# Decoder tail: the last output tile's drain and store divided between engines, and the tensor engine's per-tile waits trimmed

A Trainium2 kernel in raw Bass, reviewed for correctness before it was run.

## The reference

~~~python
import numpy as np
import jax
import jax.numpy as jnp
def _softmax(x, axis=-1):
    return jax.nn.softmax(x, axis=axis)
def _gelu(x):
    return jax.nn.gelu(x, approximate=True)
def _silu(x):
    return jax.nn.silu(x)
def _sigmoid(x):
    return jax.nn.sigmoid(x)
def _layernorm(x, axis=-1, eps=1e-05):
    m = jnp.mean(x, axis=axis, keepdims=True)
    v = jnp.var(x, axis=axis, keepdims=True)
    return (x - m) / jnp.sqrt(v + eps)
def _scatter_add(tgt, idx, src, axis=0):
    return tgt.at[idx].add(src)
def _segment_sum(src, seg, n):
    return jax.ops.segment_sum(src, seg, n)
kernel_name = 'mk_rec_standalone_d1_rec_r8_7edb0b'
def setup_inputs(seed: int=0):
    np.random.seed(seed)
    _w = jnp.asarray
    def _rec_inputs():
        import jax
        import jax.numpy as jnp
        _rk = jax.random.key(seed)
        r_x = -0.000520686 + 1.00062 * jax.random.normal(jax.random.fold_in(_rk, 1), (512, 2, 1024), jnp.float32)
        return r_x
    r_x = _rec_inputs()
    def _L0_rec_setup():
        import jax, jax.numpy as jnp
        import numpy as np
        B, L, D, F = (1024, 2, 1024, 4096)
        key = jax.random.key(seed)
        k1, k2, k3 = jax.random.split(key, 3)
        scale = 1.0 / np.sqrt(D)
        x = jax.random.normal(k1, (B, L, D), dtype=jnp.float32)
        W_enc = jax.random.normal(k2, (L, D, F), dtype=jnp.float32) * scale
        b_enc = jnp.zeros((F,), dtype=jnp.float32)
        W_dec = jax.random.normal(k3, (L, F, D), dtype=jnp.float32) * scale
        b_dec = jnp.zeros((L, D), dtype=jnp.float32)
        return {'x': x, 'W_enc': W_enc, 'b_enc': b_enc, 'W_dec': W_dec, 'b_dec': b_dec}
    _L0_rec_all = _L0_rec_setup()
    _L0_rec_in = {k: v for k, v in _L0_rec_all.items() if k in ('W_enc', 'b_enc', 'W_dec', 'b_dec')}
    del _L0_rec_all
    return {'r_x': r_x, 'L0_rec_W_enc': _L0_rec_in['W_enc'], 'L0_rec_b_enc': _L0_rec_in['b_enc'], 'L0_rec_W_dec': _L0_rec_in['W_dec'], 'L0_rec_b_dec': _L0_rec_in['b_dec']}
def reference(r_x, L0_rec_W_enc, L0_rec_b_enc, L0_rec_W_dec, L0_rec_b_dec):
    import jax
    import jax.numpy as jnp
    def _L0_rec_ref(x, W_enc, b_enc, W_dec, b_dec):
        import jax, jax.numpy as jnp
        import numpy as np
        B, L, D, F = (1024, 2, 1024, 4096)
        f = jax.nn.relu(jnp.einsum('bld,ldf->bf', x, W_enc) + b_enc)
        x_hat = jnp.einsum('bf,lfd->bld', f, W_dec) + b_dec
        return x_hat
    y = _L0_rec_ref(r_x, L0_rec_W_enc, L0_rec_b_enc, L0_rec_W_dec, L0_rec_b_dec)
    return y
_drawn_inputs = setup_inputs
def setup_inputs(seed=0):
    import zlib
    import numpy as np
    out = dict(_drawn_inputs(seed))
    spreads = {'L0_rec_b_enc': (0.0, 0.1), 'L0_rec_b_dec': (0.0, 0.1)}
    factors = {}
    for name, (base, spread) in spreads.items():
        noise = np.random.default_rng([zlib.crc32(name.encode()), seed]).standard_normal(out[name].shape)
        drawn = base * np.exp(spread * noise) if base else spread * noise
        out[name] = jnp.asarray(drawn.astype(out[name].dtype))
    for name, factor in factors.items():
        out[name] = (out[name] * factor).astype(out[name].dtype)
    return out
~~~

## The kernel before

This version passed the check below.

~~~python
from contextlib import ExitStack
import concourse.bass as bass
from concourse import mybir
def autoencoder_kernel(nc, xT, w_enc, b_enc, w_dec, b_dec, outT):
    F32 = mybir.dt.float32
    F32R = mybir.dt.float32r
    ACT = mybir.ActivationFunctionType
    ALU = mybir.AluOpType
    P = 128
    K, B = xT.shape
    LAYERS, F, D = w_dec.shape
    BANKS = 8
    W = BANKS * P
    ENC_K, DEC_K = K // P, F // P
    ENC_PASSES, DEC_PASSES = F // W, LAYERS * D // W
    assert D == W and B == 512
    SPLIT = 4
    RAW = 8
    AHEAD = SPLIT - 1
    assert ENC_K % RAW == 0 and DEC_K % RAW == 0 and RAW % SPLIT == 0
    PIECES = 4
    PIECE = W // PIECES
    WARM = 8
    ENC_ROUNDS, DEC_ROUNDS = ENC_K // RAW, DEC_K // RAW
    DEC_FIRST = ENC_PASSES * ENC_ROUNDS
    w_enc = w_enc.rearrange("l d f -> (l d) f")
    with ExitStack() as ctx:
        def sbuf(name, shape, dt=F32):
            return ctx.enter_context(nc.sbuf_tensor(name, shape, dt))
        def sem(name):
            return ctx.enter_context(nc.semaphore(name))
        x_sb = sbuf("x_sb", [P, ENC_K, B])
        f_sb = sbuf("f_sb", [P, DEC_K, B])
        w_raw = sbuf("w_raw", [P, RAW, W])
        w_hi = sbuf("w_hi", [P, SPLIT, W], F32R)
        w_lo = sbuf("w_lo", [P, SPLIT, W], F32R)
        v_hi = sbuf("v_hi", [P, SPLIT, B], F32R)
        v_lo = sbuf("v_lo", [P, SPLIT, B], F32R)
        out_sb = sbuf("out_sb", [P, BANKS, B])
        zeros = sbuf("zeros", [P, B], mybir.dt.bfloat16)
        b_enc_sb = sbuf("b_enc_sb", [P, DEC_K])
        b_dec_sb = sbuf("b_dec_sb", [P, DEC_PASSES * BANKS])
        sums = ctx.enter_context(nc.psum_tensor("sums", [P, BANKS, B], F32))
        w_loaded = [sem(f"w_loaded{s}") for s in range(RAW)]
        x_loaded = [sem(f"x_loaded{j}") for j in range(ENC_K)]
        bias_loaded = sem("bias_loaded")
        piece_loaded = [sem(f"piece_loaded{q}") for q in range(PIECES - 1)]
        hi_begun = sem("hi_begun")
        hi_helped = sem("hi_helped")
        lo_begun = sem("lo_begun")
        zeros_set = sem("zeros_set")
        hi_done = sem("hi_done")
        lo_done = sem("lo_done")
        tile_multiplied = sem("tile_multiplied")
        bank_drained = sem("bank_drained")
        stored = [sem(f"stored{m}") for m in range(BANKS)]
        block = ctx.enter_context(nc.Block())
        @block.sync
        def _(sp):
            def load_w(src, rounds, j):
                if type(rounds) is not int or rounds * RAW + j >= RAW:
                    sp.wait_ge(lo_done, rounds * RAW + (j - RAW + 1))
                sp.dma_start(w_raw[:, j % RAW, :], src).then_inc(w_loaded[j % RAW], 16)
            def store(h):
                for m in range(BANKS):
                    sp.wait_ge(bank_drained, (ENC_PASSES + h) * BANKS + m + 1)
                    row = (h * BANKS + m) * P
                    sp.dma_start(outT[row:row + P, :], out_sb[:, m, :]).then_inc(stored[m], 16)
            for j in range(ENC_K):
                sp.dma_start(x_sb[:, j, :], xT[j * P:(j + 1) * P, :]).then_inc(x_loaded[j], 16)
                if j > 0:
                    load_w(w_enc[j * P:(j + 1) * P, 0:W], 0, j)
                else:
                    for q in range(PIECES):
                        cols = slice(q * PIECE, (q + 1) * PIECE)
                        sp.dma_start(w_raw[:, 0, cols], w_enc[0:P, cols]).then_inc(
                            piece_loaded[q] if q < PIECES - 1 else w_loaded[0], 16)
            sp.dma_start(b_enc_sb[:], b_enc).then_inc(bias_loaded, 16)
            sp.dma_start(b_dec_sb[:], b_dec).then_inc(bias_loaded, 16)
            with sp.Fori(1, ENC_PASSES) as g:
                for j in range(ENC_K):
                    load_w(w_enc[j * P:(j + 1) * P, bass.ds(g * W, W)], g * ENC_ROUNDS, j)
            for h in range(DEC_PASSES):
                first = DEC_FIRST + h * DEC_ROUNDS
                for j in range(RAW):
                    load_w(w_dec[h, j * P:(j + 1) * P, :], first, j)
                if h > 0:
                    store(h - 1)
                with sp.Fori(1, DEC_ROUNDS) as r:
                    for j in range(RAW):
                        load_w(w_dec[h, bass.ds(r * (RAW * P) + j * P, P), :], r + first, j)
            store(DEC_PASSES - 1)
            for m in range(BANKS):
                sp.wait_ge(stored[m], DEC_PASSES * 16)
        @block.scalar
        def _(act):
            def hi(v, rounds, j):
                act.wait_ge(w_loaded[j % RAW], (rounds + (j // RAW + 1)) * 16)
                if type(rounds) is not int or rounds * RAW + j >= SPLIT:
                    act.wait_ge(tile_multiplied, rounds * (RAW * BANKS) + (j + 1 - SPLIT) * BANKS)
                nc.scalar.copy(v_hi[:, j % SPLIT, :], v)
                nc.scalar.copy(w_hi[:, j % SPLIT, :], w_raw[:, j % RAW, :]).then_inc(hi_done, 1)
            def hi_x(rounds, j):
                act.wait_ge(x_loaded[j], 16)
                hi(x_sb[:, j, :], rounds, j)
            def drain_encoder(g, rounds):
                act.wait_ge(bias_loaded, 32)
                for m in range(BANKS):
                    act.wait_ge(tile_multiplied, rounds * (RAW * BANKS) + (m + 1 - BANKS))
                    tile = g * BANKS + m
                    nc.scalar.activation(f_sb[:, bass.ds(tile, 1), :], sums[:, m:m + 1, :], ACT.Relu,
                                         bias=b_enc_sb[:, bass.ds(tile, 1)]).then_inc(bank_drained, 1)
            def drain_decoder(h):
                rounds = DEC_FIRST + (h + 1) * DEC_ROUNDS
                for m in range(BANKS):
                    act.wait_ge(tile_multiplied, rounds * (RAW * BANKS) + (m + 1 - BANKS))
                    if h > 0:
                        act.wait_ge(stored[m], h * 16)
                    tile = h * BANKS + m
                    nc.scalar.activation(out_sb[:, m, :], sums[:, m, :], ACT.Identity,
                                         bias=b_dec_sb[:, tile:tile + 1]).then_inc(bank_drained, 1)
            act.wait_ge(x_loaded[0], 16)
            nc.scalar.copy(v_hi[:, 0, 0:B // 2], x_sb[:, 0, 0:B // 2]).then_inc(hi_begun, 1)
            for q in range(1, PIECES):
                cols = slice(q * PIECE, (q + 1) * PIECE)
                act.wait_ge(piece_loaded[q] if q < PIECES - 1 else w_loaded[0], 16)
                nc.scalar.copy(w_hi[:, 0, cols], w_raw[:, 0, cols]).then_inc(
                    hi_begun if q < PIECES - 1 else hi_done, 1)
            for j in range(1, SPLIT):
                hi_x(0, j)
            with act.Fori(0, ENC_PASSES - 1) as g:
                for j in range(SPLIT, ENC_K):
                    hi_x(g * ENC_ROUNDS, j)
                for j in range(AHEAD):
                    hi_x((g + 1) * ENC_ROUNDS, j)
                drain_encoder(g, (g + 1) * ENC_ROUNDS)
                hi_x((g + 1) * ENC_ROUNDS, AHEAD)
            for j in range(SPLIT, ENC_K):
                hi_x((ENC_PASSES - 1) * ENC_ROUNDS, j)
            act.wait_ge(bank_drained, (ENC_PASSES - 1) * BANKS)
            for j in range(AHEAD):
                hi(f_sb[:, j, :], DEC_FIRST, j)
            drain_encoder(ENC_PASSES - 1, DEC_FIRST)
            act.wait_ge(bank_drained, ENC_PASSES * BANKS)
            for h in range(DEC_PASSES):
                first = DEC_FIRST + h * DEC_ROUNDS
                for j in range(AHEAD, RAW):
                    hi(f_sb[:, j, :], first, j)
                with act.Fori(1, DEC_ROUNDS) as r:
                    for j in range(RAW):
                        hi(f_sb[:, bass.ds(r * RAW + j, 1), :], r + first, j)
                if h + 1 < DEC_PASSES:
                    for j in range(AHEAD):
                        hi(f_sb[:, j, :], first + DEC_ROUNDS, j)
                drain_decoder(h)
        @block.vector
        def _(dve):
            def lo(v, rounds, j):
                dve.wait_ge(hi_done, rounds * RAW + (j + 1))
                nc.vector.tensor_tensor(v_lo[:, j % SPLIT, :], v, v_hi[:, j % SPLIT, :].bitcast(F32),
                                        ALU.subtract)
                nc.vector.tensor_tensor(w_lo[:, j % SPLIT, :], w_raw[:, j % RAW, :],
                                        w_hi[:, j % SPLIT, :].bitcast(F32),
                                        ALU.subtract).then_inc(lo_done, 1)
            nc.vector.memset(zeros[:], 0.0).then_inc(zeros_set, 1)
            dve.wait_ge(piece_loaded[0], 16)
            nc.vector.tensor_copy(w_hi[:, 0, 0:PIECE], w_raw[:, 0, 0:PIECE]).then_inc(hi_helped, 1)
            dve.wait_ge(x_loaded[0], 16)
            nc.vector.tensor_copy(v_hi[:, 0, B // 2:], x_sb[:, 0, B // 2:]).then_inc(hi_helped, 1)
            dve.wait_ge(hi_begun, 1)
            dve.wait_ge(hi_helped, 2)
            nc.vector.tensor_tensor(v_lo[:, 0, :], x_sb[:, 0, :], v_hi[:, 0, :].bitcast(F32),
                                    ALU.subtract).then_inc(lo_begun, 1)
            for q in range(PIECES):
                cols = slice(q * PIECE, (q + 1) * PIECE)
                if 0 < q < PIECES - 1:
                    dve.wait_ge(hi_begun, q + 1)
                elif q == PIECES - 1:
                    dve.wait_ge(hi_done, 1)
                nc.vector.tensor_tensor(w_lo[:, 0, cols], w_raw[:, 0, cols], w_hi[:, 0, cols].bitcast(F32),
                                        ALU.subtract).then_inc(lo_begun if q < PIECES - 1 else lo_done, 1)
            for j in range(1, ENC_K):
                lo(x_sb[:, j, :], 0, j)
            with dve.Fori(1, ENC_PASSES) as g:
                for j in range(ENC_K):
                    lo(x_sb[:, j, :], g * ENC_ROUNDS, j)
            for h in range(DEC_PASSES):
                first = DEC_FIRST + h * DEC_ROUNDS
                with dve.Fori(0, DEC_ROUNDS) as r:
                    for j in range(RAW):
                        lo(f_sb[:, bass.ds(r * RAW + j, 1), :], r + first, j)
        @block.tensor
        def _(pe):
            def multiply(rounds, j, start=False, stop=False, drained=None):
                pe.wait_ge(hi_done, rounds * RAW + (j + 1))
                pe.wait_ge(lo_done, rounds * RAW + (j + 1))
                s = j % SPLIT
                for m in range(BANKS):
                    if drained is not None:
                        pe.wait_ge(bank_drained, drained + (m + 1))
                    cols = slice(m * P, (m + 1) * P)
                    out = sums[:, m, :]
                    nc.tensor.matmul(out, w_hi[:, s, cols], v_hi[:, s, :], start=start, stop=False)
                    nc.tensor.matmul(out, w_hi[:, s, cols], v_lo[:, s, :], start=False, stop=False)
                    nc.tensor.matmul(out, w_lo[:, s, cols], v_hi[:, s, :], start=False,
                                     stop=stop).then_inc(tile_multiplied, 1)
            pe.wait_ge(zeros_set, 1)
            for _ in range(WARM):
                nc.tensor.matmul(sums[:, BANKS - 1, :], zeros[:, 0:P], zeros[:], start=True, stop=True)
            for m in range(BANKS):
                q = m * P // PIECE
                if m == 0:
                    pe.wait_ge(hi_helped, 2)
                if q < PIECES - 1:
                    pe.wait_ge(hi_begun, q + 1)
                else:
                    pe.wait_ge(hi_done, 1)
                cols = slice(m * P, (m + 1) * P)
                out = sums[:, m, :]
                nc.tensor.matmul(out, w_hi[:, 0, cols], v_hi[:, 0, :], start=True, stop=False)
                if m == 0:
                    pe.wait_ge(lo_begun, 1)
                nc.tensor.matmul(out, w_hi[:, 0, cols], v_lo[:, 0, :], start=False, stop=False)
                if q < PIECES - 1:
                    pe.wait_ge(lo_begun, q + 2)
                else:
                    pe.wait_ge(lo_done, 1)
                nc.tensor.matmul(out, w_lo[:, 0, cols], v_hi[:, 0, :], start=False,
                                 stop=False).then_inc(tile_multiplied, 1)
            with pe.Fori(0, ENC_PASSES) as g:
                for j in range(1, ENC_K):
                    multiply(g * ENC_ROUNDS, j, stop=j == ENC_K - 1)
                multiply((g + 1) * ENC_ROUNDS, 0, start=True, drained=g * BANKS)
            for h in range(DEC_PASSES):
                first = DEC_FIRST + h * DEC_ROUNDS
                if h > 0:
                    multiply(first, 0, start=True, drained=(ENC_PASSES + h - 1) * BANKS)
                for j in range(1, RAW):
                    multiply(first, j)
                with pe.Fori(1, DEC_ROUNDS - 1) as r:
                    for j in range(RAW):
                        multiply(r + first, j)
                for j in range(RAW):
                    multiply(first + DEC_ROUNDS - 1, j, stop=j == RAW - 1)
def kernel(r_x, L0_rec_W_enc, L0_rec_b_enc, L0_rec_W_dec, L0_rec_b_dec):
    import numpy as np
    import concourse.bacc as bacc
    from concourse.bass_utils import run_bass_kernel_spmd
    x, w_enc, b_enc, w_dec, b_dec = (np.asarray(a) for a in (
        r_x, L0_rec_W_enc, L0_rec_b_enc, L0_rec_W_dec, L0_rec_b_dec))
    batch, layers, width = x.shape
    arrays = {
        "xT": np.ascontiguousarray(x.reshape(batch, layers * width).T),
        "w_enc": np.ascontiguousarray(w_enc),
        "b_enc": np.ascontiguousarray(b_enc.reshape(-1, 128).T),
        "w_dec": np.ascontiguousarray(w_dec),
        "b_dec": np.ascontiguousarray(b_dec.reshape(-1, 128).T),
    }
    nc = bacc.Bacc("TRN2", target_bir_lowering=False, num_devices=1)
    args = [nc.dram_tensor(name, a.shape, mybir.dt.from_np(a.dtype), kind="ExternalInput").ap()
            for name, a in arrays.items()]
    out = nc.dram_tensor("outT", (layers * width, batch), mybir.dt.float32, kind="ExternalOutput").ap()
    autoencoder_kernel(nc, *args, out)
    result = run_bass_kernel_spmd(nc, [arrays], core_ids=[0])
    outT = result.results[0]["outT"]
    return np.ascontiguousarray(outT.T).reshape(batch, layers, width)
~~~

## The change

The change shortens the end of the kernel, where one PSUM tile is left to add bias to and store after the last matmul. ScalarE drains the left 256 columns of the last tile while VectorE, idle by then, drains the right 256 with a `tensor_scalar` add. The two halves go out as separate DMAs from the SP and ACT queues. The tensor engine also drops its wait on `hi_done` in `multiply`, because `lo_done` already implies it.

~~~diff
--- before.py
+++ after.py
@@ -53,17 +53,19 @@
         lo_done = sem("lo_done")
         tile_multiplied = sem("tile_multiplied")
         bank_drained = sem("bank_drained")
         stored = [sem(f"stored{m}") for m in range(BANKS)]
+        right_drained = sem("right_drained")
+        right_stored = sem("right_stored")
         block = ctx.enter_context(nc.Block())
         @block.sync
         def _(sp):
             def load_w(src, rounds, j):
                 if type(rounds) is not int or rounds * RAW + j >= RAW:
                     sp.wait_ge(lo_done, rounds * RAW + (j - RAW + 1))
                 sp.dma_start(w_raw[:, j % RAW, :], src).then_inc(w_loaded[j % RAW], 16)
-            def store(h):
-                for m in range(BANKS):
+            def store(h, tiles=BANKS):
+                for m in range(tiles):
                     sp.wait_ge(bank_drained, (ENC_PASSES + h) * BANKS + m + 1)
                     row = (h * BANKS + m) * P
                     sp.dma_start(outT[row:row + P, :], out_sb[:, m, :]).then_inc(stored[m], 16)
             for j in range(ENC_K):
@@ -88,9 +90,12 @@
                     store(h - 1)
                 with sp.Fori(1, DEC_ROUNDS) as r:
                     for j in range(RAW):
                         load_w(w_dec[h, bass.ds(r * (RAW * P) + j * P, P), :], r + first, j)
-            store(DEC_PASSES - 1)
+            store(DEC_PASSES - 1, BANKS - 1)
+            sp.wait_ge(bank_drained, (ENC_PASSES + DEC_PASSES) * BANKS)
+            sp.dma_start(outT[outT.shape[0] - P:, 0:B // 2], out_sb[:, BANKS - 1, 0:B // 2]).then_inc(
+                stored[BANKS - 1], 16)
             for m in range(BANKS):
                 sp.wait_ge(stored[m], DEC_PASSES * 16)
         @block.scalar
         def _(act):
@@ -116,9 +121,10 @@
                     act.wait_ge(tile_multiplied, rounds * (RAW * BANKS) + (m + 1 - BANKS))
                     if h > 0:
                         act.wait_ge(stored[m], h * 16)
                     tile = h * BANKS + m
-                    nc.scalar.activation(out_sb[:, m, :], sums[:, m, :], ACT.Identity,
+                    cols = slice(0, B // 2 if tile == DEC_PASSES * BANKS - 1 else B)
+                    nc.scalar.activation(out_sb[:, m, cols], sums[:, m, cols], ACT.Identity,
                                          bias=b_dec_sb[:, tile:tile + 1]).then_inc(bank_drained, 1)
             act.wait_ge(x_loaded[0], 16)
             nc.scalar.copy(v_hi[:, 0, 0:B // 2], x_sb[:, 0, 0:B // 2]).then_inc(hi_begun, 1)
             for q in range(1, PIECES):
@@ -152,8 +158,12 @@
                 if h + 1 < DEC_PASSES:
                     for j in range(AHEAD):
                         hi(f_sb[:, j, :], first + DEC_ROUNDS, j)
                 drain_decoder(h)
+            act.wait_ge(right_drained, 1)
+            act.dma_start(outT[outT.shape[0] - P:, B // 2:], out_sb[:, BANKS - 1, B // 2:]).then_inc(
+                right_stored, 16)
+            act.wait_ge(right_stored, 16)
         @block.vector
         def _(dve):
             def lo(v, rounds, j):
                 dve.wait_ge(hi_done, rounds * RAW + (j + 1))
@@ -188,12 +198,16 @@
                 first = DEC_FIRST + h * DEC_ROUNDS
                 with dve.Fori(0, DEC_ROUNDS) as r:
                     for j in range(RAW):
                         lo(f_sb[:, bass.ds(r * RAW + j, 1), :], r + first, j)
+            dve.wait_ge(tile_multiplied, (DEC_FIRST + DEC_PASSES * DEC_ROUNDS) * RAW * BANKS)
+            dve.wait_ge(stored[BANKS - 1], (DEC_PASSES - 1) * 16)
+            nc.vector.tensor_scalar(out_sb[:, BANKS - 1, B // 2:], sums[:, BANKS - 1, B // 2:],
+                                    b_dec_sb[:, DEC_PASSES * BANKS - 1:DEC_PASSES * BANKS], None,
+                                    ALU.add).then_inc(right_drained, 1)
         @block.tensor
         def _(pe):
             def multiply(rounds, j, start=False, stop=False, drained=None):
-                pe.wait_ge(hi_done, rounds * RAW + (j + 1))
                 pe.wait_ge(lo_done, rounds * RAW + (j + 1))
                 s = j % SPLIT
                 for m in range(BANKS):
                     if drained is not None:
~~~

## The check

The check is the build for the chip, then a run in the instruction-level simulator with its race detector on. The run must end, and the outputs must be finite and agree with the reference within bounds. The ways it can end:

A. it passes
B. a data race: two accesses to the same memory (SBUF, PSUM or DRAM) that nothing orders, a PSUM bank conflict among them
C. a semaphore race: a wait that different increments can meet, or an increment or clear that is not ordered with a wait and can change what the wait sees
D. deadlock or hang: instructions wait on each other for ever, whether the build finds the cycle, the simulator stops, or the run times out
E. NaN or inf turns up in an output or on the way
F. wrong values: finite, but they differ from the reference by more than the check allows
G. a read of memory that was never written or still holds another tile's data, or an access out of bounds
H. the build refuses the kernel: no space, an operand or instruction that the hardware rules do not allow, or a check of the builder such as low-precision accumulation
I. the chip stops the program with an error

## The review, before the run

The sizes are ENC_K=16, DEC_K=32, ENC_PASSES=4, DEC_PASSES=2, ENC_ROUNDS=2, DEC_ROUNDS=4 and DEC_FIRST=8.

**PSUM bank 7 at the end (least trusted).** `sums` is `[P, BANKS, B]` fp32 with B=512, so each `sums[:, m, :]` is exactly one 2 KiB bank.
- In the last pass ScalarE reads `sums[:, 7, 0:256]` and VectorE reads `sums[:, 7, 256:512]`. Both cover all 128 partitions, so they share one bank and all four quadrants.
- ScalarE's wait is `rounds * (RAW * BANKS) + (m + 1 - BANKS)` = 16·64 + 0 = 1024. VectorE's wait is `(DEC_FIRST + DEC_PASSES * DEC_ROUNDS) * RAW * BANKS` = 1024. The same matmul completion releases both.
- VectorE's other wait, `stored[BANKS - 1]` ≥ 16, refers to pass 0 and was met long before.
- `right_drained` is waited on by ScalarE only after `drain_decoder(h)`, so it does not order ScalarE's bank-7 read against VectorE's read in either direction.
- ScalarE may still be finishing bank 6, but that is only timing. Nothing keeps the two reads apart.
- The Trainium skill's PSUM page says two engines may not access one bank and quadrant together. It includes a ScalarE read against a VectorE read at disjoint columns, and the hardware raises a collision instead of arbitrating.
- The byte ranges are disjoint and both accesses are reads, so a byte-level detector would stay silent. One that applies the bank rule would report this pair.
- The earlier version had no such pair: ScalarE alone drained PSUM, and `bank_drained` ordered the tensor engine's reuse.

**Removed `hi_done` wait.** `lo` waits `hi_done` ≥ rounds·8+j+1 before the subtract that increments `lo_done` to the same count. The wait on `lo_done` therefore covers `w_hi` and `v_hi` transitively. The old code already relied on such a chain: SP overwrites `w_raw`, which ScalarE reads, after waiting only on `lo_done`. Safe.

**`tile_multiplied`.** There are 64 encoder and 64 decoder K tiles, each with 8 increments, giving 1024. The new VectorE wait is reachable and exact.

**`bank_drained`.** The encoder gives 32 and the decoder 16, for 48. The shortened last activation still increments once. `store(DEC_PASSES - 1, BANKS - 1)` waits for up to 47, and the left-half DMA waits for 48. Safe.

**`stored[7]`.** Pass 0 gives 16 and the left half gives 16, which meets the final wait of 32. The left DMA is issued after bank drain 48, and ScalarE reaches that drain only after waiting for 16. The two DMAs never overlap on this semaphore, so VectorE's wait for 16 can only be met by the pass-0 store.

**`right_drained` and `right_stored`.** Each has one producer and one consumer, at 1 and 16. `act.wait_ge(right_stored, 16)` keeps the block open until the store lands. There is no wait cycle: VectorE needs only tensor-engine progress and an old store.

**`out_sb[:, 7, 256:]`.** ScalarE wrote it in pass 0 and SP's DMA read it. VectorE waits for that DMA before overwriting, and ScalarE waits `right_drained` before the new store. ScalarE's pass-1 write covers only columns 0:256. Safe.

**`b_dec_sb`.** VectorE has no direct wait on `bias_loaded`. ScalarE waits for 32 in `drain_encoder`, and VectorE later waits on `hi_done` increments that follow it. Ordered.

**Output indices.** `outT.shape[0] - P` is 1920, the row of tile 15. The halves `0:B // 2` and `B // 2:` are disjoint and complete. The bias column is `DEC_PASSES * BANKS - 1` = 15, which matches.

**Operands and numerics.** The `tensor_scalar` takes one PSUM tensor input and a `[P, 1]` fp32 pointer scalar, and writes fp32 to SBUF, which is legal. An fp32 add of the bias equals the Identity activation. The last bank has seen `stop=True`, and no unwritten bytes are read.

Only the shared bank stays open, and no line of code closes it.

A 0.34, B 0.59, C 0.02, D 0.01, E 0.005, F 0.01, G 0.005, H 0.01, I 0.01.

Forecast: B

## The result

The version failed with a data race.

~~~text
PsumBankConflict: PSUM bank conflict (core 0): DVE READ(sums) and the earlier Activation READ(sums) both use PSUM bank 7, partitions 0-31, and nothing orders them: the earlier instruction is Activation instruction #306 and engine DVE is only synchronized with Activation instructions through #298. Two engines may not access one 2048-byte PSUM bank within the same 32-partition quadrant at the same time, reads included and whether or not their bytes overlap (here partitions 0-127 on Activation and 0-127 on DVE): the bank is one single-ported RAM per partition and the hardware does not arbitrate. On trn2 the NEFF runs to completion and NRT reports TRAINIUM_NC_ERROR_TYPE_PSUM_COLLISION (NRT_EXEC_COMPLETED_WITH_ERR, code 1004), a colliding read can return corrupted data and a colliding Activation or DVE write is mostly dropped; measured for every pairing of a PE write, an Activation read or write and a DVE read or write in one block, clean across quadrants and across banks. Order the two with a semaphore wait, or put them on different banks. (neuron-cc's scheduler fences such pairs, in a pass concourse does not run; Tile serializes the accesses to each PSUM bank.)
Prior Instruction I-1220 : ACT Activation wait:S[stored7]>=16 out=[dt.float32@out_sb_set+3584:[[4096, 128], [1, 256]]] in=[dt.float32@sums_set+3584:[[4096, 128], [1, 256]], dt.float32@b_dec_sb_set+15:[[16, 128], [1, 1]], 1, 0] func=ActivationFunctionType.Identity  update:S[bank_drained]++1
Current Instruction I-1609 : DVE TensorScalarPtr wait:S[stored7]>=16 out=[dt.float32@out_sb_set+3840:[[4096, 128], [1, 256]]] in=[dt.float32@sums_set+3840:[[4096, 128], [1, 256]], dt.float32@b_dec_sb_set+15:[[16, 128], [1, 1]]] op0=AluOpType.add reverse0=False op1=AluOpType.bypass reverse1=False apply_transpose=False is_tensor_scalar_addr=False is_scalar_tensor_tensor=False is_tensor_tensor_scan=False negate_second_output=False  update:S[right_drained]++1
~~~

## The repair

A later version passed the same check. Against the failing version:

~~~diff
--- before.py
+++ after.py
@@ -20,7 +20,7 @@
     assert ENC_K % RAW == 0 and DEC_K % RAW == 0 and RAW % SPLIT == 0
     PIECES = 4
     PIECE = W // PIECES
-    WARM = 8
+    WARM = 6
     ENC_ROUNDS, DEC_ROUNDS = ENC_K // RAW, DEC_K // RAW
     DEC_FIRST = ENC_PASSES * ENC_ROUNDS
     w_enc = w_enc.rearrange("l d f -> (l d) f")
@@ -54,8 +54,6 @@
         tile_multiplied = sem("tile_multiplied")
         bank_drained = sem("bank_drained")
         stored = [sem(f"stored{m}") for m in range(BANKS)]
-        right_drained = sem("right_drained")
-        right_stored = sem("right_stored")
         block = ctx.enter_context(nc.Block())
         @block.sync
         def _(sp):
@@ -63,8 +61,8 @@
                 if type(rounds) is not int or rounds * RAW + j >= RAW:
                     sp.wait_ge(lo_done, rounds * RAW + (j - RAW + 1))
                 sp.dma_start(w_raw[:, j % RAW, :], src).then_inc(w_loaded[j % RAW], 16)
-            def store(h, tiles=BANKS):
-                for m in range(tiles):
+            def store(h):
+                for m in range(BANKS):
                     sp.wait_ge(bank_drained, (ENC_PASSES + h) * BANKS + m + 1)
                     row = (h * BANKS + m) * P
                     sp.dma_start(outT[row:row + P, :], out_sb[:, m, :]).then_inc(stored[m], 16)
@@ -91,10 +89,7 @@
                 with sp.Fori(1, DEC_ROUNDS) as r:
                     for j in range(RAW):
                         load_w(w_dec[h, bass.ds(r * (RAW * P) + j * P, P), :], r + first, j)
-            store(DEC_PASSES - 1, BANKS - 1)
-            sp.wait_ge(bank_drained, (ENC_PASSES + DEC_PASSES) * BANKS)
-            sp.dma_start(outT[outT.shape[0] - P:, 0:B // 2], out_sb[:, BANKS - 1, 0:B // 2]).then_inc(
-                stored[BANKS - 1], 16)
+            store(DEC_PASSES - 1)
             for m in range(BANKS):
                 sp.wait_ge(stored[m], DEC_PASSES * 16)
         @block.scalar
@@ -122,8 +117,7 @@
                     if h > 0:
                         act.wait_ge(stored[m], h * 16)
                     tile = h * BANKS + m
-                    cols = slice(0, B // 2 if tile == DEC_PASSES * BANKS - 1 else B)
-                    nc.scalar.activation(out_sb[:, m, cols], sums[:, m, cols], ACT.Identity,
+                    nc.scalar.activation(out_sb[:, m, :], sums[:, m, :], ACT.Identity,
                                          bias=b_dec_sb[:, tile:tile + 1]).then_inc(bank_drained, 1)
             act.wait_ge(x_loaded[0], 16)
             nc.scalar.copy(v_hi[:, 0, 0:B // 2], x_sb[:, 0, 0:B // 2]).then_inc(hi_begun, 1)
@@ -159,10 +153,6 @@
                     for j in range(AHEAD):
                         hi(f_sb[:, j, :], first + DEC_ROUNDS, j)
                 drain_decoder(h)
-            act.wait_ge(right_drained, 1)
-            act.dma_start(outT[outT.shape[0] - P:, B // 2:], out_sb[:, BANKS - 1, B // 2:]).then_inc(
-                right_stored, 16)
-            act.wait_ge(right_stored, 16)
         @block.vector
         def _(dve):
             def lo(v, rounds, j):
@@ -199,11 +189,6 @@
                 with dve.Fori(0, DEC_ROUNDS) as r:
                     for j in range(RAW):
                         lo(f_sb[:, bass.ds(r * RAW + j, 1), :], r + first, j)
-            dve.wait_ge(tile_multiplied, (DEC_FIRST + DEC_PASSES * DEC_ROUNDS) * RAW * BANKS)
-            dve.wait_ge(stored[BANKS - 1], (DEC_PASSES - 1) * 16)
-            nc.vector.tensor_scalar(out_sb[:, BANKS - 1, B // 2:], sums[:, BANKS - 1, B // 2:],
-                                    b_dec_sb[:, DEC_PASSES * BANKS - 1:DEC_PASSES * BANKS], None,
-                                    ALU.add).then_inc(right_drained, 1)
         @block.tensor
         def _(pe):
             def multiply(rounds, j, start=False, stop=False, drained=None):
@@ -221,26 +206,29 @@
             pe.wait_ge(zeros_set, 1)
             for _ in range(WARM):
                 nc.tensor.matmul(sums[:, BANKS - 1, :], zeros[:, 0:P], zeros[:], start=True, stop=True)
-            for m in range(BANKS):
-                q = m * P // PIECE
-                if m == 0:
+            for q in range(PIECES):
+                banks = range(q * PIECE // P, (q + 1) * PIECE // P)
+                if q == 0:
                     pe.wait_ge(hi_helped, 2)
                 if q < PIECES - 1:
                     pe.wait_ge(hi_begun, q + 1)
                 else:
                     pe.wait_ge(hi_done, 1)
-                cols = slice(m * P, (m + 1) * P)
-                out = sums[:, m, :]
-                nc.tensor.matmul(out, w_hi[:, 0, cols], v_hi[:, 0, :], start=True, stop=False)
-                if m == 0:
+                for m in banks:
+                    nc.tensor.matmul(sums[:, m, :], w_hi[:, 0, m * P:(m + 1) * P], v_hi[:, 0, :],
+                                     start=True, stop=False)
+                if q == 0:
                     pe.wait_ge(lo_begun, 1)
-                nc.tensor.matmul(out, w_hi[:, 0, cols], v_lo[:, 0, :], start=False, stop=False)
+                for m in banks:
+                    nc.tensor.matmul(sums[:, m, :], w_hi[:, 0, m * P:(m + 1) * P], v_lo[:, 0, :],
+                                     start=False, stop=False)
                 if q < PIECES - 1:
                     pe.wait_ge(lo_begun, q + 2)
                 else:
                     pe.wait_ge(lo_done, 1)
-                nc.tensor.matmul(out, w_lo[:, 0, cols], v_hi[:, 0, :], start=False,
-                                 stop=False).then_inc(tile_multiplied, 1)
+                for m in banks:
+                    nc.tensor.matmul(sums[:, m, :], w_lo[:, 0, m * P:(m + 1) * P], v_hi[:, 0, :],
+                                     start=False, stop=False).then_inc(tile_multiplied, 1)
             with pe.Fori(0, ENC_PASSES) as g:
                 for j in range(1, ENC_K):
                     multiply(g * ENC_ROUNDS, j, stop=j == ENC_K - 1)
~~~

## Which parts matter

Each of these was run through the same check:

- only the part of the repair at lines 23 to 23 (from `WARM = 8`) of the failing version: failed with a data race, as before
- only the part of the repair at lines 94 to 126 (from `store(DEC_PASSES - 1, BANKS - 1)`) of the failing version: failed with a data race, as before
- only the part of the repair at lines 162 to 165 (from `act.wait_ge(right_drained, 1)`) of the failing version: failed with a data race, as before
- the repair without its part at lines 23 to 23 (from `WARM = 8`) of the failing version: passed the check
- the repair without its part at lines 57 to 67 (from `right_drained = sem("right_drained")`) of the failing version: passed the check

## Why

**The fault.** The change has two engines drain the two halves of one PSUM bank. `sums` is `[P, BANKS, B]` in fp32 with B = 512, so `sums[:, 7, :]` is exactly one 2048-byte bank.

In `drain_decoder(1)`, ScalarE now reads `sums[:, m, cols]` with `cols` = 0:256 when m = 7. VectorE's new `tensor_scalar` reads `sums[:, BANKS - 1, B // 2:]`. The tool's offsets agree: 7·512 = 3584 for ScalarE and 3584 + 256 = 3840 for VectorE. Both span partitions 0-127, so all four quadrants are shared.

**Why nothing orders them.**
- For bank 7, ScalarE waits for `tile_multiplied` ≥ 16·64 + (7 + 1 − 8) = 1024. VectorE waits for (8 + 2·4)·8·8 = 1024. The last matmul releases both.
- Both also wait for `stored[7]` ≥ 16, which is pass 0's store.
- `right_drained` makes ScalarE wait only after `drain_decoder(h)`, that is, after its read. VectorE waits on nothing that ScalarE's last read produces.

The message says VectorE is synchronized with Activation instructions through #298 and the offending read is #306. `drain_decoder(1)` holds eight activations and bank 7 is the last, so #298 fits the last `w_hi` copy before the drain, which VectorE follows through `hi_done`. This match is a count from the code; the message does not state it.

The byte ranges are disjoint and both accesses are reads, but the rule goes by bank and quadrant.

**What removes it.** The repair gives up the split. It deletes VectorE's tail, including the `tensor_scalar`, and returns ScalarE's activation to `sums[:, m, :]`. With no VectorE access to `sums` left, the conflicting pair is gone. This is a cure, not a silenced check.

Two more pieces follow from that:
- `store(DEC_PASSES - 1)` returns because one engine again fills the whole tile.
- ScalarE's `act.wait_ge(right_drained, 1)` must go, since nothing would raise that semaphore, and its DMA goes because the full store covers those columns.

**What the runs show.** Restoring lines 94 to 126 alone (the full-width activation and store) still failed. So did removing lines 162 to 165 alone. In both, VectorE's read of bank 7 stays, which agrees with the explanation.

`WARM = 6` is irrelevant: alone it failed, and the repair without it passed. Lines 57 to 67 are not needed either: the repair without that part passed, so the unused semaphores and the `tiles` argument do no harm.

The regrouped first-tile matmuls run on the tensor engine at the start of the kernel and do not touch this pair. No run isolates them. The repair does not put back the `hi_done` wait in `multiply` and still passes, so that removal was not the fault.

**A smaller repair, not run.** Keep the split and add `dve.wait_ge(bank_drained, (ENC_PASSES + DEC_PASSES) * BANKS)` before the `tensor_scalar`. ScalarE's increment for bank 7 makes the count 48, so its read would come first. This serializes the two halves and gives up their overlap. Splitting at partition 64 instead of column 256 would keep the overlap in different quadrants, though each engine would then still stream all 512 columns of its partitions; that is also not run.

**Not settled.** Deleting VectorE's tail was not run alone, nor was the repair without that deletion. By the code, deleting it alone would leave ScalarE waiting on `right_drained` forever.

## On a chip

Yes, if the two reads overlap in time, which nothing prevents, since one matmul completion releases both; ScalarE may still be finishing bank 6 at that point. The Trainium skill's PSUM page reports that a ScalarE read against a VectorE read in one bank and quadrant, at disjoint columns too, raises `PSUM_COLLISION` (status 1004) and mostly returns wrong data to the readers. This kernel itself was not shown running on a chip.

## The review in hindsight

The review was right. The deciding step was to compute both thresholds, 1024 for ScalarE's bank-7 drain and 1024 for VectorE's new wait. It then checked two more semaphores for an edge between the two reads: `stored[7]` is an old event, and `right_drained` is waited on only after ScalarE's read. It also translated the column split into one bank and four shared quadrants, instead of stopping at disjoint bytes.

Its weakness is the weight it gave to the doubt near the end of that section: "The byte ranges are disjoint and both accesses are reads, so a byte-level detector would stay silent." That left 0.34 on a pass. The doubt concerned the detector, since the review had already found the pair unordered by any line of code. Outcome B of the check names a PSUM bank conflict, so the doubt could have been closed from the text.

Its closing of the removed `hi_done` wait holds up: the repaired version passes without that wait.

## What to carry to other kernels

When a PSUM drain is divided between ScalarE and VectorE, check the bank and the 32-partition quadrant, not the byte ranges: two reads of disjoint columns in one bank and quadrant still conflict. Write down each engine's wait value; if the same matmul completion releases both and neither waits on the other, directly or through another engine, nothing orders them. Look at dividing such work by whole banks or by quadrants, or at making one access wait on the increment that the other access itself raises; then check every remaining pair on that bank again, the tensor engine's writes included.
